# A change to a kernel

A Trainium2 kernel in raw Bass. Each change is traced through the code before it is run; then its result is given, and at the end why.

## The inputs

From the reference program:

~~~python
kernel_name = 'mk_gnn_ffn_d1_gnn_r32_d83b63'
~~~

The reference program's inputs, by name, type and shape:

~~~text
x: float32 [3125, 256]
src: int32 [53125]
dst: int32 [53125]
L0_gnn_W1: float32 [256, 256]
L0_gnn_b1: float32 [256]
L0_gnn_W2: float32 [256, 256]
L0_gnn_b2: float32 [256]
L0_gnn_W_ih: float32 [768, 256]
L0_gnn_b_ih: float32 [768]
L0_gnn_W_hh: float32 [768, 256]
L0_gnn_b_hh: float32 [768]
L0_ffn_Wg: float32 [256, 8]
L0_ffn_bg: float32 [8]
L0_ffn_bias: float32 [8]
L0_ffn_W1: float32 [8, 256, 512]
L0_ffn_b1: float32 [8, 512]
L0_ffn_W2: float32 [8, 512, 256]
L0_ffn_b2: float32 [8, 256]
~~~

## The kernel

This version passes the check below. Parts that the changes do not touch are left out, as marked.

~~~python
from contextlib import ExitStack
from math import prod
import concourse.bass as bass
from concourse import mybir
F32 = mybir.dt.float32
F32R = mybir.dt.float32r
F16 = mybir.dt.float16
F8 = mybir.dt.float8e4
I32 = mybir.dt.int32
U16 = mybir.dt.uint16
U32 = mybir.dt.uint32
ALU = mybir.AluOpType
ACT = mybir.ActivationFunctionType
AX = mybir.AxisListType
P = 128
N = 3125
D = 256
E = 53125
STEPS = 6
DT = D // P
NT = (N + P - 1) // P
# ... lines 22 to 31 left out
SW = 16
NSL = (N + SW - 1) // SW
GROUP = 28
RING = 2
DEEP = 4
NSL = (NSL + GROUP - 1) // GROUP * GROUP
TURNS = NSL // GROUP
ACOLS = NSL * SW
KEY = 512
NCH = (E + P - 1) // P
BE = P // 2
NB = (E + BE - 1) // BE
CG = (NB + P - 1) // P
CB = (CG + 1) // 2 * P
SLOTS = 3
TURN_SLOTS = GROUP * SLOTS
# ... lines 48 to 53 stand in the diff
assert TURNS == NW
USES = (NT + 1) // 2
USE_WIN = [max(w for w in range(NW) if WIN_T0[w] <= min(2 * u + 1, NT - 1)) for u in range(USES)]
FUSED_WIN = [max(w for w in range(NW) if FUSED_COL[w] <= min(2 * u + 1, NT - 1) * P + P - 1) for u in range(USES)]
EARLY = sum(max(USE_WIN[u], FUSED_WIN[u]) < NW - 1 for u in range(USES))
assert EARLY == 10 and USES == 13
RELU_BUILD = 9
TWIN = P // 2
TWIN_COL = (NT - 1) * P
assert TAIL <= TWIN
# ... lines 64 to 82 left out
def gnn_ffn(nc, x, src, dst, W1, b1, W2, b2, W_ih, b_ih, W_hh, b_hh, Wg, bg, bias, F1, fb1, F2, fb2, out):
    stack = ExitStack()
    with stack:
        sems = {}
        def sem(name):
            if name not in sems:
                sems[name] = stack.enter_context(nc.semaphore(name))
            return sems[name]
        used = [0]
        def allocator(scope):
            start = used[0]
            def give_back():
                used[0] = start
            scope.callback(give_back)
            def allocate(name, shape, dt):
                width = {F32: 4, F32R: 4, I32: 4, U32: 4, F16: 2, U16: 2, F8: 1}[dt]
                used[0] += (prod(shape[1:]) * width + 31) // 32 * 32
                return scope.enter_context(nc.sbuf_tensor(name, shape, dt))
            return allocate
        def skip_to(allocate, name, offset):
            if used[0] < offset:
                allocate(name, [P, (offset - used[0]) // 4], F32)
        sb = allocator(stack)
        bank = [stack.enter_context(nc.psum_tensor(f"bank{i}", [P, 512], F32)) for i in range(8)]
        ident = sb("ident", [P, P], F32)
        slow_flag = sb("slow_flag", [1, 1], I32)
        at_state = used[0]
        gnn = ExitStack()
        gb = allocator(gnn)
        x_hi = gb("x_hi", [P, DT, NPAD], F16)
        x_lo = gb("x_lo", [P, DT, NPAD], F16)
        w1t = [gb(f"w1t_{p}", [P, DT, D], F16) for p in ("hi", "lo")]
        wct = [gb(f"wct_{p}", [P, DT, G3], F16) for p in ("hi", "lo")]
        wht = [gb(f"wht_{p}", [P, DT, G3], F16) for p in ("hi", "lo")]
        b1_all = gb("b1_all", [P, 1, D], F32)
        ones_h = gb("ones_h", [P, P], F16)
# ... lines 119 to 124 left out
        prep = ExitStack()
        pp = allocator(prep)
        xa = pp("xa", [P, NT, D], F32)
# ... lines 128 to 132 left out
        e_src = pp("e_src", [P, CG, P], I32)
        e_dst = pp("e_dst", [P, CG, P], I32)
        e_f = [pp(f"e_f{i}", [P, CG, P], F32) for i in range(3)]
        lim = pp("lim", [P, 2, CG], F32)
        wcn = pp("wcn", [P, GT, D], F32)
        e_tmp = pp("e_tmp", [P, CG, P], I32)
        prep.close()
        at_adj = used[0]
        adj_scope = ExitStack()
        planes_scope = ExitStack()
        planes = allocator(planes_scope)("planes", [P, 2, NT, 512], F16)
        planes_scope.close()
        adj = allocator(adj_scope)("adj", [P, NT, ACOLS], F8)
        edge_scope = ExitStack()
# ... lines 147 to 154 stand in the diff
        edge_scope.close()
        steps = ExitStack()
        ss = allocator(steps)
# ... lines 158 to 169 stand in the diff
        row_t = bb("row_t", [P, CB], F32)
        slot_id = bb("slot_id", [P, SLOTS], F32)
        part_id = bb("part_id", [P, CG], F32)
        slot_key = bb("slot_key", [P, NSL, SLOTS], F32)
        slot_row = bb("slot_row", [P, NSL, SLOTS], F32)
        turn_row = bb("turn_row", [P, TURN_SLOTS, 2], F16)
        deg_key = bb("deg_key", [P, NSL * SLOTS, 2], F16)
        deg_keyi = bb("deg_keyi", [P, NSL * SLOTS], I32)
        deg_hot = bb("deg_hot", [P, GROUP, SLOTS, SW], F16)
        iota_key = bb("iota_key", [P, NT * SW], F16)
        iota_row = bb("iota_row", [P, P], F16)
        slice_off = bb("slice_off", [P, NSL], F32)
        hot_key = [bb(f"hot_key{s}", [P, NT * SW], F16) for s in range(DEEP * SLOTS)]
        hot_row = [bb(f"hot_row{s}", [P, 2, SLOTS, P], F16) for s in range(2)]
        stage = [bb(f"stage{i}", [P, NT, 2 * SW], F8) for i in range(2)]
        over = bb("over", [P, NSL], F32)
        fill_rows = bb("fill_rows", [P, TT, ROW], F32)
        bound_row = bb("bound_row", [1, 2 * 2 * P], I32)
        bound = bb("bound", [P, 2, 2], I32)
        slice_id = bb("slice_id", [P, 2], F32)
        bnd = bb("bnd", [P, 2, 2], F32)
        small = bb("small", [P, 16], F32)
        smalli = bb("smalli", [P, 16], I32)
        b1_rows = bb("b1_rows", [P, D], F16)
        b1_col = bb("b1_col", [P, DT], F32)
        b2_col = bb("b2_col", [P, DT], F32)
        bih_col = bb("bih_col", [P, GT], F32)
        bhh_col = bb("bhh_col", [P, GT], F32)
        col_diag = bb("col_diag", [P, 2 * DT, P], F32)
        peak = bb("peak", [P, 2, GT], F32)
        gate_mul = bb("gate_mul", [P, 2, GT], F32)
# ... lines 201 to 206 stand in the diff
        bs.close()
        x_end = [m[:, NW % 2].rearrange("p t n -> p (t n)").bitcast(F32) for m in (m_hi, m_lo)]
        late = ExitStack()
        lb = allocator(late)
        x1 = lb("x1", [P, NT, D], F32)
        x2_rows = [lb(f"x2_rows{i}", [P, n, ROW], F32) for i, n in enumerate((4, 4, WIN_TILES[-1]))]
        top = lb("top", [P, 2, NT], F32)
        mv2 = lb("mv2", [P, NT, 2], F32)
        rstd2 = lb("rstd2", [P, NT], F32)
# ... lines 216 to 221 left out
        all_ones = lb("all_ones", [P, P], F16)
        before = lb("before", [P, P], F16)
# ... lines 224 to 236 left out
        chosen = lb("chosen", [P, 4, NX], F16)
# ... lines 238 to 240 left out
        split_scope = ExitStack()
        sp_b = allocator(split_scope)
        raw = [x2_rows[i][:].rearrange("p t d -> p (t d)")[:, 0:HID] for i in range(2)]
        pair = sp_b("pair", [P, 2, HID], F32R)
        split_scope.close()
        x2t = lb("x2t", [P, DT, 512], F32)
        late.close()
        steps.close()
        adj_scope.close()
        gnn.close()
        ffn = ExitStack()
        fb = allocator(ffn)
# ... lines 253 to 277 left out
        assert used[0] <= at_build
        ffn.close()
# ... lines 280 to 285 left out
        plane_dram = [nc.dram_tensor(f"plane_scratch{i}", (P, NT, ACOLS), F16, kind="Internal").ap() for i in range(2)]
        started = nc.dram_tensor("started", (TT, NX), F32, kind="Internal").ap()
        x_kept = [nc.dram_tensor(f"x_kept{i}", (P, DT * NPAD), F16, kind="Internal").ap() for i in range(2)]
# ... lines 289 to 291 left out
        EXACT_STORED = 32 * NSL + 1
# ... lines 293 to 316 left out
        def _(sp):
            sp.wait_ge(sem("edges_clear"), 2)
            whole = NB - 2
# ... lines 320 to 328 left out
            last = E - (NB - 1) * BE
# ... lines 330 to 338 left out
            sp.dma_start(xa[:, 0:NT - 1, :], x[0:(NT - 1) * P, :].rearrange("(t p) d -> p t d", p=P)).then_inc(sem("x_in"), 16)
            sp.dma_start(xa[0:TAIL, NT - 1, :], x[(NT - 1) * P:N, :]).then_inc(sem("x_in"), 16)
# ... lines 341 to 347 left out
            sp.wait_ge(sem("bound_col"), 1)
            sp.dma_start(bound_dram.rearrange("(t p) b -> p t b", p=P), bound[:]).then_inc(sem("bound_out"), 16)
# ... lines 350 to 356 left out
            with sp.If(slow > 0):
                with sp.Fori(0, NSL) as sl:
                    c0 = sp.snap(sl * SW)
                    sp.wait_ge(sem("exact_split"), sl + 1)
                    for i in range(2):
                        sp.dma_start(plane_dram[i][:, :, bass.ds(c0, SW)], exact_part[i][:].rearrange("p (q c) -> p q c", c=SW))\
# ... lines 363 to 411 left out
        def _(pool):
# ... lines 413 to 419 left out
            pool.memset(xa[:, NT - 1, :], 0.0).then_inc(sem("xa_clear"), 1)
# ... lines 421 to 424 left out
            pool.iota(block_id[:], [[1, CG * P]], base=0, channel_multiplier=0, allow_small_or_imprecise_dtypes=True).then_inc(sem("iotas"), 1)
            pool.iota(slice_id[:], [[P, 2]], base=0, channel_multiplier=1, allow_small_or_imprecise_dtypes=True).then_inc(sem("iotas"), 1)
            pool.iota(iota_key[:], [[1, NT * SW]], base=0, channel_multiplier=0, allow_small_or_imprecise_dtypes=True).then_inc(sem("iotas"), 1)
            pool.iota(iota_row[:], [[1, P]], base=0, channel_multiplier=0, allow_small_or_imprecise_dtypes=True).then_inc(sem("iotas"), 1)
            pool.iota(slice_off[:], [[KEY, NSL]], base=0, channel_multiplier=0, allow_small_or_imprecise_dtypes=True).then_inc(sem("iotas"), 1)
            pool.iota(slot_id[:], [[2, SLOTS]], base=0, channel_multiplier=0, allow_small_or_imprecise_dtypes=True).then_inc(sem("iotas"), 1)
            pool.iota(part_id[:], [[P, CG]], base=0, channel_multiplier=1, allow_small_or_imprecise_dtypes=True).then_inc(sem("iotas"), 1)
# ... lines 432 to 434 left out
            pool.tensor_tensor(rstd[:], rstd[:], expo[:], ALU.pow).then_inc(sem("rstd_ready"), 1)
            for p in range(NSL // 2):
                pool.wait_ge(sem("stage_full"), 2 * p + 2)
                pool.tensor_copy(adj[:].bitcast(U32)[:, :, p * (2 * SW // 4):(p + 1) * (2 * SW // 4)], stage[p % 2][:].bitcast(U32)).then_inc(sem("stage_free"), 1)
            slow = read_slow_flag(pool)
            with pool.If(slow > 0):
                with pool.Fori(0, NSL) as sl:
                    pool.wait_ge(sem("exact_hi"), sl + 2)
                    pool.tensor_tensor(exact_part[1][:], exact_sum[:], exact_part[0][:], ALU.subtract).then_inc(sem("exact_split"), 1)
# ... lines 444 to 467 left out
            for c in range(CHUNKS):
# ... lines 469 to 476 left out
                pool.tensor_tensor(pair[:, 1, :], raw[c % 2], pair[:, 0, :].bitcast(F32), ALU.subtract).then_inc(sem("chunk_lo"), 1)
# ... lines 478 to 483 left out
            def scale(w):
# ... lines 485 to 497 left out
            scale(0)
            for w in range(1, NW):
                scale(w)
# ... lines 501 to 523 left out
        def _(dve):
            chain = [0]
            def link(ins):
                chain[0] += 1
                ins.then_inc(sem("dve_prep"), 1)
                dve.wait_ge(sem("dve_prep"), chain[0])
            v = nc.vector
            dve.wait_ge(sem("edges"), 16 * 12)
            link(v.tensor_scalar(e_tmp[:], e_dst[:], -SW, (KEY // SW).bit_length() - 1, ALU.bitwise_and, ALU.arith_shift_left))
            link(v.scalar_tensor_tensor(e_tmp[:], e_dst[:], SW - 1, e_tmp[:], ALU.bitwise_and, ALU.bitwise_or))
            link(v.tensor_copy(e_f[2][:], e_dst[:]))
            link(v.tensor_scalar(e_dst[:], e_src[:], 127, None, ALU.bitwise_and))
            link(v.tensor_copy(e_f[1][:], e_dst[:]))
            link(v.tensor_scalar(e_src[:], e_src[:], -P, (P // SW).bit_length() - 1, ALU.bitwise_and, ALU.arith_shift_right))
            link(v.tensor_tensor(e_tmp[:], e_tmp[:], e_src[:], ALU.bitwise_or))
            v.tensor_copy(e_f[0][:], e_tmp[:]).then_inc(sem("keys"), 1)
            v.tensor_reduce(lim[:, 0, :], e_f[2][:, :, 0:BE], AX.X, ALU.min).then_inc(sem("lims"), 1)
            v.tensor_reduce(lim[:, 1, :], e_f[2][:, :, 0:BE], AX.X, ALU.max).then_inc(sem("lims"), 1)
            dve.wait_ge(sem("lims"), 2)
            dve.wait_ge(sem("ident_ready"), 1)
            for m in range(2):
# ... lines 545 to 577 stand in the diff
            dve.wait_ge(sem("first_b"), 1)
            link(v.tensor_tensor(slot_key[:], bank[3][:, 0:NSL].rearrange("p (n a) -> p n a", a=1).broadcast_to([P, NSL, SLOTS]),
                                 slot_id[:].rearrange("p (a s) -> p a s", a=1).broadcast_to([P, NSL, SLOTS]), ALU.add))
            for g in range(CG):
                last = v.tensor_scalar(picked[:, g, :], slot_key[:].rearrange("p n s -> p (n s)"), part_id[:, g:g + 1], None, ALU.is_equal)
            last.then_inc(sem("picked"), 1)
            dve.wait_ge(sem("x_in"), 32)
            for t in range(NT):
                last = v.bn_stats(st[:, t, :], xa[:, t, :])
            link(last)
            for t in range(NT):
                last = v.bn_aggr(mv[:, t, :], st[:, t, :])
            link(last)
            v.tensor_scalar(rstd[:], mv[:, :, 1], 1e-5, XS ** -2, ALU.add, ALU.mult).then_inc(sem("var_ready"), 1)
            dve.wait_ge(inputs, INPUTS)
            for t in range(DT):
                link(v.tensor_reduce(small[:, t:t + 1], w1n[:, t, :], AX.X, ALU.add, apply_absolute_value=True))
            link(v.tensor_reduce(small[:, 2:4], b1_col[:].rearrange("p (t a) -> p t a", a=1), AX.X, ALU.add, apply_absolute_value=True))
            link(v.scalar_tensor_tensor(small[:, 4:6], small[:, 0:2], 16.0, small[:, 2:4], ALU.mult, ALU.add))
            link(v.tensor_scalar(smalli[:, 0:2], small[:, 4:6].bitcast(I32), 0xFF << 23, None, ALU.bitwise_and))
            link(v.tensor_scalar(smalli[:, 0:2], smalli[:, 0:2], float(20 << 23), None, ALU.max))
            link(v.tensor_scalar(smalli[:, 2:4], smalli[:, 0:2], -1.0, float(264 << 23), ALU.mult, ALU.add))
            link(v.tensor_scalar(smalli[:, 4:6], smalli[:, 0:2], float(-((14 - DEG_BITS) << 23)), None, ALU.add))
            sc = smalli[:].bitcast(F32)
            for t in range(DT):
                v.tensor_scalar(w1n[:, t, :], w1n[:, t, :], sc[:, 2 + t:3 + t], None, ALU.mult)
                link(v.tensor_scalar(small[:, 6 + t:7 + t], b1_col[:, t:t + 1], sc[:, 2 + t:3 + t], XS, ALU.mult, ALU.mult))
# ... lines 605 to 610 stand in the diff
            v.tensor_reduce(peak[:, 0, :], whn[:], AX.X, ALU.max, apply_absolute_value=True).then_inc(sem("w1_scaled"), 1)
            v.tensor_tensor(gate_bias[:, 0:4], bih_col[:, 0:4], bhh_col[:, 0:4], ALU.add)
            v.tensor_copy(gate_bias[:, 4:6], bih_col[:, 4:6])
            dve.wait_ge(sem("slot_sums"), 1)
            half_n = NSL // 2
            for h in range(2):
                v.tensor_tensor(slot_key[:, h * half_n:(h + 1) * half_n, :], bank[2 + h][:, 0:half_n * SLOTS].rearrange("p (n s) -> p n s", s=SLOTS),
                                slice_off[:, h * half_n:(h + 1) * half_n].rearrange("p (n a) -> p n a", a=1).broadcast_to([P, half_n, SLOTS]), ALU.subtract)
            for h in range(2):
                last = v.tensor_copy(slot_row[:, h * half_n:(h + 1) * half_n, :], bank[h][:, 0:half_n * SLOTS].rearrange("p (n s) -> p n s", s=SLOTS))
            link(last)
            link(v.tensor_copy(deg_keyi[:], slot_key[:].rearrange("p n s -> p (n s)")))
            link(v.tensor_scalar(deg_keyi[:], deg_keyi[:], ~(KEY - SW), None, ALU.bitwise_and))
            v.tensor_scalar(deg_key[:], deg_keyi[:].rearrange("p (n a) -> p n a", a=1).broadcast_to([P, NSL * SLOTS, 2]), float(KEY), -1.0, ALU.min, ALU.max).then_inc(sem("slot_tables"), 1)
            def state_part(u):
                m = min(2, NT - 2 * u) * P
                dve.wait_ge(sem("xt_hi"), u + 1)
                ins = v.tensor_tensor(x_lo[:, :, 2 * P * u:2 * P * u + m],
                                      bank[2 + u % 2][:, 0:DT * m].rearrange("p (t n) -> p t n", t=DT),
                                      x_hi[:, :, 2 * P * u:2 * P * u + m], ALU.subtract) if u < USES - 1 else None
                for h in range(2 if u == USES - 1 else 0):
                    c0 = TWIN_COL + h * TWIN
                    ins = v.tensor_tensor(x_lo[:, :, c0:c0 + TWIN],
# ... lines 634 to 643 stand in the diff
            v.tensor_copy(b1_all[:, 0, :], bank[5][:, 0:D])
            link(v.tensor_copy(b1_rows[32:33, :], bank[5][32:33, 0:D]))
            v.tensor_tensor(b1_rows[32:33, :], bank[5][32:33, 0:D], b1_rows[32:33, :], ALU.subtract).then_inc(sem("b1_done"), 1)
            dve.wait_ge(sem("w_hi"), 1)
            v.tensor_tensor(w1t[1][:], bank[4][:].rearrange("p (t j) -> p t j", t=DT), w1t[0][:], ALU.subtract).then_inc(sem("w_lo"), 1)
            for u in range(X_EARLY):
                state_part(u)
            for c in range(3):
                dve.wait_ge(sem("wc_sums"), c + 1)
                last = v.tensor_reduce(peak[:, 1, 2 * c:2 * c + 2], bank[4 + c][:].rearrange("p (o j) -> p o j", o=2), AX.X, ALU.max, apply_absolute_value=True)
# ... lines 654 to 656 left out
            link(v.tensor_scalar(peak[:, 0, :].bitcast(I32), peak[:, 0, :].bitcast(I32), float(101 << 23), None, ALU.max))
            v.tensor_scalar(gate_mul[:, 0, :].bitcast(I32), peak[:, 0, :].bitcast(I32), -1.0, float(268 << 23), ALU.mult, ALU.add)
            v.tensor_scalar(gate_mul[:, 1, :].bitcast(I32), peak[:, 0, :].bitcast(I32), -1.0, float(264 << 23), ALU.mult, ALU.add)
            link(v.tensor_scalar(gate_unit[:].bitcast(I32), peak[:, 0, :].bitcast(I32), float(-(14 << 23)), None, ALU.add))
# ... lines 661 to 668 left out
            for i, wt in enumerate((wht, wct)):
                for j in range(4):
                    t, c = j // 2, j % 2
                    dve.wait_ge(sem("w_hi"), 2 + 4 * i + j)
                    v.tensor_tensor(wt[1][:, t, c * 384:(c + 1) * 384], bank[4 * i + j % 2][:, 0:384],
                                    wt[0][:, t, c * 384:(c + 1) * 384], ALU.subtract).then_inc(sem("w_lo"), 1)
                    if X_EARLY + 4 * i + j < USES:
                        state_part(X_EARLY + 4 * i + j)
            def relu_lo(g, u, again="", first=False):
                m = min(2, NT - 2 * u)
                dve.wait_ge(sem(again + "relu_hi"), g + 1)
                if u == USES - 1:
                    twin = r_hi[TWIN:P, NT - 1, :]
                    v.scalar_tensor_tensor(twin, bank[4 + u % 4 if first else 2 + u % 2][TWIN:P, 0:D], 0.0, twin, ALU.max, ALU.subtract)\
                     .then_inc(sem(again + "relu_lo"), 1)
                    return
                v.scalar_tensor_tensor(r_lo[:, 2 * u:2 * u + m, :].rearrange("p t d -> p (t d)"), bank[4 + u % 4 if first else 2 + u % 2][:, 0:m * D], 0.0,
                                       r_hi[:, 2 * u:2 * u + m, :].rearrange("p t d -> p (t d)"), ALU.max, ALU.subtract)\
                 .then_inc(sem(again + "relu_lo"), 1)
            def msg_lo(s, w, f, again=""):
                n, c0 = columns_of(s, w, again)
                dve.wait_ge(sem(again + "msg_hi"), half(s, w, f) + 1)
                v.scalar_tensor_tensor(m_lo[:, w % 2, f, 0:n], bank[f][:, 0:n], msg_unit[:, 0:1], m_hi[:, w % 2, f, 0:n], ALU.mult, ALU.subtract)\
# ... lines 692 to 736 left out
            def state_lo(s, w, again=""):
                n, c0 = columns_of(s, w, again)
                dve.wait_ge(sem(again + "state_hi"), NW * s + w + 1)
                ins = v.tensor_tensor(x_lo[:, :, c0:c0 + n], x_new[:, :, 0:n], x_hi[:, :, c0:c0 + n], ALU.subtract)
                if w == NW - 1:
                    m = c0 + n - TWIN_COL
                    ins = v.tensor_tensor(x_lo[:, :, TWIN_COL + TWIN:TWIN_COL + TWIN + m], x_new[:, :, n - m:n],
                                          x_hi[:, :, TWIN_COL + TWIN:TWIN_COL + TWIN + m], ALU.subtract)
                ins.then_inc(sem(again + "state_lo"), 1)
            def step_end(s):
# ... lines 747 to 754 left out
                    gate_op(s, NW - 1, 0, k)
                relu_lo(g + 6, 6)
                relu_lo(g + 7, 7)
                for k in range(5, GATE_OPS):
                    gate_op(s, NW - 1, 0, k)
                gate_op(s, NW - 1, 1, 0)
                relu_lo(g + 8, 8)
                relu_lo(g + 9, 9)
# ... lines 763 to 768 stand in the diff
                    if g:
                        dve.wait_ge(sem("hots_full"), g)
                    v.tensor_copy(turn_row[:], slot_row[:, g:g + GROUP, :].rearrange("p n (s a) -> p (n s) a", a=1).broadcast_to([P, TURN_SLOTS, 2])).then_inc(sem("turn_row"), 1)
                    dve.wait_ge(sem("turn_row"), i + 1)
                if g >= DEEP:
                    dve.wait_ge(sem("slice_full"), g - DEEP + (1 if b % 2 else 2))
                if b == GROUP // 2:
                    if i:
                        dve.wait_ge(sem("deg_sum"), i)
                    v.tensor_tensor(deg_hot[:].rearrange("p b s (c two) -> p (b s) c two", two=2),
                                    iota_row[:, 0:SW].rearrange("p (a c two) -> p a c two", a=1, two=2).broadcast_to([P, TURN_SLOTS, SW // 2, 2]),
                                    deg_key[:, i * TURN_SLOTS:(i + 1) * TURN_SLOTS, :].rearrange("p n (a two) -> p n a two", a=1)
                                    .broadcast_to([P, TURN_SLOTS, SW // 2, 2]), ALU.is_equal).then_inc(sem("deg_hot"), 1)
                if b % 2 == 0:
                    v.tensor_tensor(hot_row[b // 2 % 2][:].rearrange("p b s (r two) -> p (b s) r two", two=2),
                                    iota_row[:].rearrange("p (a r two) -> p a r two", a=1, two=2).broadcast_to([P, 2 * SLOTS, P // 2, 2]),
                                    turn_row[:, b * SLOTS:(b + 2) * SLOTS, :].rearrange("p n (a two) -> p n a two", a=1)
                                    .broadcast_to([P, 2 * SLOTS, P // 2, 2]), ALU.is_equal)
                for s in range(SLOTS):
                    k = (b % DEEP) * SLOTS + s
                    last = v.tensor_scalar(hot_key[k][:], iota_key[:], slot_key[:, g, s:s + 1], None, ALU.is_equal)
                last.then_inc(sem("hots_full"), 1)
            def beside(w, b):
                if w == -1 and b % 3 == 1 and b >= 4:
# ... lines 793 to 798 stand in the diff
                    msg_lo(FIRST, w - 1, 1)
                if w >= 2 and b == 3:
                    state_lo(FIRST, w - 2)
                if w >= 0 and b == 17:
                    msg_lo(FIRST, w, 0)
                for f, places in enumerate(((6, 8, 9, 10, 10, 13, 13, 14, 14), (18, 20, 21, 22, 22, 25, 25, 26, 26))):
                    if w >= 1 and b in places:
                        for k in range(GATE_OPS):
                            if places[k] == b:
                                gate_op(FIRST, w - 1, f, k)
            dve.wait_ge(sem("slot_tables"), 1)
            v.memset(small[:, 0:1], 0.0).then_inc(sem("gate_ops"), LEAD)
            for g in range(NSL):
# ... lines 812 to 820 left out
            dve.wait_ge(sem("stage_full"), NSL)
            link(v.tensor_reduce(more[:, SL_T:SL_T + 1], over[:], AX.X, ALU.max))
            link(v.tensor_scalar(more[:, SL_T:SL_T + 1], more[:, SL_T:SL_T + 1], -float(EXACT8), None, ALU.add))
            link(v.tensor_reduce(more[:, SL_T + 1:SL_T + 2], more[:, 0:SL_T + 1], AX.X, ALU.max))
            v.tensor_scalar(more[:, SL_T + 1:SL_T + 2], more[:, SL_T + 1:SL_T + 2], 0.0, None, ALU.max).then_inc(sem("more"), 1)
# ... lines 826 to 835 left out
            with dve.If(slow > 0):
# ... lines 837 to 839 left out
                with dve.Fori(0, NSL) as sl:
                    first = dve.value_load(bound_row[0:1, bass.ds(2 * sl, 1)], min_val=0, max_val=NCH)
                    end = dve.value_load(bound_row[0:1, bass.ds(2 * sl + 1, 1)], min_val=0, max_val=NCH)
                    with dve.If(end > first):
                        with dve.Fori(first, end) as c:
                            dve.wait_ge(sem("chunk_used"), dve.snap(taken) + 1)
                            v.tensor_scalar(hot_row[0][:, 0, 0, :], iota_row[:], row_t[:, bass.ds(c, 1)], None, ALU.is_equal)
                            v.tensor_scalar(hot_key[0][:], iota_key[:], slice_off[:, bass.ds(sl, 1)], key_t[:, bass.ds(c, 1)],
# ... lines 848 to 859 left out
                slow_link(v.tensor_reduce(small[:, 0:1], degree[:, 0:N], AX.X, ALU.max))
                slow_link(v.tensor_scalar(smalli[:, 0:1], small[:, 0:1].bitcast(I32), 0xFF << 23, None, ALU.bitwise_and))
                slow_link(v.tensor_scalar(smalli[:, 0:1], smalli[:, 0:1], -1.0, float(253 << 23), ALU.mult, ALU.add))
                slow_link(v.tensor_scalar(msg_unit[:].bitcast(I32), smalli[:, 0:1], float((127 - DEG_BITS) << 23), None, ALU.min))
                slow_link(v.tensor_scalar(small[:, 0:1], msg_unit[:], 2.0 ** DEG_BITS, None, ALU.mult))
                slow_link(v.tensor_scalar(smalli[:, 0:1], small[:, 0:1].bitcast(I32), -1.0, float(254 << 23), ALU.mult, ALU.add))
                for i in range(2):
                    v.tensor_scalar(wht[i][:], wht[i][:], small[:, 0:1], None, ALU.mult)
                v.tensor_scalar(deg_w[:], deg_w[:], small[:, 0:1], None, ALU.mult)
                v.tensor_scalar(hn_bias[:], hn_bias[:], small[:, 0:1], None, ALU.mult)
                slow_link(v.tensor_scalar(gate_unit[:], gate_unit[:], smalli[:, 0:1].bitcast(F32), None, ALU.mult))
                v.memset(small[:, 1:2], 0.0).then_inc(sem("re_gate_ops"), LEAD)
# ... lines 872 to 886 left out
            v.memset(small[:, 0:1], 0.0).then_inc(sem("build_over"), 1)
# ... lines 888 to 903 left out
            def normalise(w):
                t0, nt, x2 = WIN_T0[w], WIN_TILES[w], x2_rows[own(w)]
                for j in range((nt + 1) // 2):
                    t, m = t0 + 2 * j, min(2, nt - 2 * j)
                    n = TAIL if t == NT - 1 else P
                    dve.wait_ge(sem("rows"), rows_before(w) + j + 1)
                    xs = x1[0:n, t:t + m, :].rearrange("p t d -> p (t d)")
                    v.scalar_tensor_tensor(xs, bank[tail_bank(w) + j][0:n, 0:m * D], 1.0 / XS, xs, ALU.mult, ALU.add).then_inc(sem("x1_sum"), 1)
                dve.wait_ge(sem("x1_sum"), rows_before(w + 1))
                for k in range(nt):
                    last = v.bn_stats(st2[:, k, :], x1[:, t0 + k, :])
                link(last)
                for k in range(nt):
                    last = v.bn_aggr(mv2[:, t0 + k, :], st2[:, k, :])
                link(last)
                v.tensor_scalar(rstd2[:, t0:t0 + nt], mv2[:, t0:t0 + nt, 1], 1e-5, None, ALU.add).then_inc(sem("var2"), 1)
                if 2 <= w < NW - 1:
                    dve.wait_ge(sem(f"scattered{own(w)}"), scattered_by(w - 2))
                v.tensor_copy(x2[:, 0:nt, D], token[:, t0:t0 + nt])
                dve.wait_ge(sem("rstd2"), w + 1)
                for k in range(nt):
                    last = v.tensor_scalar(x2[:, k, 0:D], x1[:, t0 + k, :], mv2[:, t0 + k, 0:1], rstd2[:, t0 + k:t0 + k + 1], ALU.subtract, ALU.mult)
                last.then_inc(sem("x2_norm"), 1)
            def choose(w):
# ... lines 928 to 931 left out
                for k in range(2):
                    first = x2_rows[own(w)][:, 0:nt, D + 1] if k == 0 else second_id[:, 0:nt]
                    link(v.tensor_reduce(top[:, k, t0:t0 + nt], lg, AX.X, ALU.max))
                    link(v.tensor_tensor(c, lg, over_experts(top[:, k, t0:t0 + nt], nt), ALU.is_equal))
                    link(v.scalar_tensor_tensor(c, c, float(-NX), eid_far[:, 0:nt, :], ALU.mult, ALU.add))
                    link(v.tensor_reduce(first, c, AX.X, ALU.min))
# ... lines 938 to 943 left out
                v.tensor_tensor(x2_rows[own(w)][:, 0:nt, D + 2], top[:, 1, t0:t0 + nt], top[:, 0, t0:t0 + nt], ALU.subtract).then_inc(sem("diff_kept"), 1)
            def place(w):
# ... lines 946 to 953 left out
                link(v.tensor_reduce(slot_f[:, :, 0:nt], slot_at[:, :, 0:nt, :], AX.X, ALU.add))
# ... lines 955 to 961 left out
            v.tensor_scalar(eid_far[:], eid[:], float(NX), None, ALU.add)
# ... lines 963 to 968 left out
            for w in range(1, NW):
                msg_lo(LAST, w, 0)
                if w >= 2:
                    normalise(w - 2)
# ... lines 973 to 980 left out
            normalise(NW - 2)
            gates(LAST, NW - 1, 1)
            choose(NW - 2)
            normalise(NW - 1)
# ... lines 985 to 988 left out
            link(v.tensor_tensor(tiles_f[:], filled[:], base[:], ALU.subtract))
            link(v.tensor_scalar(tiles_f[:], tiles_f[:], float(TILE - 1), float(TILE), ALU.add, ALU.max))
            link(v.tensor_copy(tiles_i[:], tiles_f[:]))
            v.tensor_scalar(tiles_of[:], tiles_i[:], TILE.bit_length() - 1, None, ALU.arith_shift_right).then_inc(sem("tiles_of"), 1)
            def split_tile(n):
                kept = meta[:, bass.ds(n, 1), :, :].rearrange("p a j c -> p (a j) c")
                dve.wait_ge(sem("tile_hi"), n + 1)
                v.tensor_tensor(xt_lo[:].rearrange("p t n -> p (t n)"), bank[4][:], xt_hi[:].bitcast(F32).rearrange("p t n -> p (t n)"), ALU.subtract)\
# ... lines 997 to 999 left out
            def hidden_lo(n):
                for h in range(HT):
                    dve.wait_ge(sem("h_hi"), HT * n + (h + 1))
                    v.tensor_tensor(h_lo[:, h, :], act_h[:, h, :], h_hi[:, h, :].bitcast(F32), ALU.subtract).then_inc(sem("h_lo"), 1)
            def output(e, n):
# ... lines 1005 to 1012 left out
                v.scalar_tensor_tensor(share[:], meta_now[:, :, 1], float(e), meta_now[:, :, 2], ALU.is_equal, ALU.max).then_inc(sem("dest_part"), 1)
# ... lines 1014 to 1046 left out
        @block.scalar
        def _(act):
            a = nc.scalar
            def state_part(u):
                m = min(2, NT - 2 * u) * P
                act.wait_ge(sem("xt"), u + 1)
                xt = bank[2 + u % 2][:, 0:DT * m].rearrange("p (t n) -> p t n", t=DT)
                if u < USES - 1:
                    a.activation(x_hi[:, :, 2 * P * u:2 * P * u + m], xt, ACT.Copy).then_inc(sem("xt_hi"), 1)
# ... lines 1056 to 1067 stand in the diff
                for j in range(4):
                    t, c = j // 2, j % 2
                    act.wait_ge(sem("w_tr"), 7 + 4 * i + j)
                    a.activation(wt[0][:, t, c * 384:(c + 1) * 384], bank[4 * i + j % 2][:, 0:384], ACT.Copy).then_inc(sem("w_hi"), 1)
                    if X_EARLY + 4 * i + j < USES:
                        state_part(X_EARLY + 4 * i + j)
            def relu_hi(g, u, again="", first=False):
                m = min(2, NT - 2 * u)
                act.wait_ge(sem(again + "relu_sums"), g + 1)
                a.activation(r_hi[:, 2 * u:2 * u + m, :].rearrange("p t d -> p (t d)"), bank[4 + u % 4 if first else 2 + u % 2][:, 0:m * D], ACT.Relu)\
                 .then_inc(sem(again + "relu_hi"), 1)
            def msg_hi(s, w, f, again=""):
                n, c0 = columns_of(s, w, again)
                act.wait_ge(sem(again + "msg_sums"), half(s, w, f) + 1)
                a.activation(m_hi[:, w % 2, f, 0:n], bank[f][:, 0:n], ACT.Copy, scale=msg_unit[:, 0:1]).then_inc(sem(again + "msg_hi"), 1)
            def gate_act(s, w, f, k, again=""):
# ... lines 1084 to 1086 left out
                if k == 0:
                    a.activation(gate_a[:, 0:n], gate_a[:, 0:n], ACT.Sigmoid, bias=gate_bias[:, f:f + 1], scale=gate_unit[:, f:f + 1]).then_inc(acts, 1)
                elif k == 1:
                    a.activation(gate_z[:, 0:n], gate_z[:, 0:n], ACT.Sigmoid, bias=gate_bias[:, 2 + f:3 + f], scale=gate_unit[:, 2 + f:3 + f]).then_inc(acts, 1)
                else:
                    a.activation(gate_a[:, 0:n], gate_a[:, 0:n], ACT.Tanh, bias=gate_bias[:, 4 + f:5 + f], scale=gate_unit[:, 4 + f:5 + f]).then_inc(acts, 1)
# ... lines 1093 to 1095 left out
            def state_hi(s, w, again=""):
                n, c0 = columns_of(s, w, again)
                act.wait_ge(sem(again + "gate_ops"), half(s, w, 2) * GATE_OPS + LEAD)
                ins = a.activation(x_hi[:, :, c0:c0 + n], x_new[:, :, 0:n], ACT.Copy)
                if w == NW - 1:
                    m = c0 + n - TWIN_COL
                    ins = a.activation(x_hi[:, :, TWIN_COL + TWIN:TWIN_COL + TWIN + m], x_new[:, :, n - m:n], ACT.Copy)
                ins.then_inc(sem(again + "state_hi"), 1)
            def b1_fill(t, u):
# ... lines 1105 to 1109 left out
                a.activation(bank[2 + u % 2][:, 0:m * D].rearrange("p (k d) -> p k d", d=D), b1_all[:].broadcast_to([P, m, D]), ACT.Copy)\
# ... lines 1111 to 1139 left out
            def evict(g):
# ... lines 1141 to 1144 left out
                a.activation(stage[g // 2 % 2][:, :, (b % 2) * SW:(b % 2 + 1) * SW], bank[2 + (g + i) % RING][:, 0:NT * SW].rearrange("p (q c) -> p q c", c=SW),
                             ACT.Copy, saturate=False, accum_out=over[:, g:g + 1]).then_inc(sem("stage_full"), 1)
                if b == GROUP - 1:
                    act.wait_ge(sem("deg_sum"), i + 1)
                    a.activation(degree[:, i * TURN_COLS:(i + 1) * TURN_COLS], bank[2 + (g + 1 + i) % RING][:, 0:TURN_COLS], ACT.Copy).then_inc(sem("deg_done"), 1)
# ... lines 1150 to 1163 left out
            for g in range(NSL):
# ... lines 1165 to 1178 left out
            with act.If(slow > 0):
                with act.Fori(0, NSL) as sl:
                    act.wait_ge(sem("exact_full"), sl + 1)
                    act.wait_ge(sem("exact_stored"), 32 * sl + 1)
                    a.activation(exact_sum[:], bank[0][:, 0:NT * SW], ACT.Copy)
                    a.activation(exact_part[0][:], bank[0][:, 0:NT * SW], ACT.Copy).then_inc(sem("exact_hi"), 1)
# ... lines 1185 to 1204 left out
            act.wait_ge(sem("stage_free"), NSL // 2)
# ... lines 1206 to 1210 left out
            act.dma_start(bg_b[:, 1, :], bias.rearrange("(a e) -> a e", a=1).broadcast_to([P, NX])).then_inc(sem("gate_in"), 16)
# ... lines 1212 to 1229 left out
            def x2_columns(w):
# ... lines 1231 to 1234 left out
                for f in range(DT):
                    last = a.activation(x2t[:, f, 0:n], bank[tail_bank(w) + f][:, 0:n], ACT.Copy)
# ... lines 1237 to 1259 left out
            def tile_hi(n):
                act.wait_ge(sem("turned"), n + 2)
                a.activation(exp_now[:], slot_x[:, :, D + 2], ACT.Exp)
                a.activation(xt_hi[:].rearrange("p t n -> p (t n)"), bank[4][:], ACT.Copy).then_inc(sem("tile_hi"), 1)
            def hidden(e, n):
                for h in range(HT):
                    act.wait_ge(sem("h_lo"), HT * n + (h + 1))
                    act.wait_ge(sem("h_sums"), HT * n + (h + 1))
                    a.activation(act_h[:, h, :], bank[h][:, 0:TILE], ACT.Relu, bias=hid_bias[:, e * HT + h:e * HT + h + 1]).then_inc(sem("h_act"), 1)
            def hidden_hi(n):
                for h in range(HT):
                    act.wait_ge(sem("h_act"), HT * n + (HT + h + 1))
                    act.wait_ge(sem("y_part"), HT * n + (h + 1))
                    a.activation(h_hi[:, h, :], act_h[:, h, :], ACT.Copy).then_inc(sem("h_hi"), 1)
# ... lines 1274 to 1297 left out
        def _(pe):
# ... lines 1299 to 1301 left out
            for i in range(2):
                for g in range(2 * CB // P):
                    src_ = min(g, CG - 1)
                    last = nc.tensor.transpose(bank[2 * i + g // 4][:, g % 4 * P:(g % 4 + 1) * P], e_f[i][:, src_, :], ident[:])
            last.then_inc(sem("keys_t"), 1)
            pe.wait_ge(sem("diags"), 1)
            pe.wait_ge(sem("ones_ready"), 1)
            for m in range(2):
                for g in range(CG):
                    last = mm(bank[4 + 2 * m + g // 4][:, g % 4 * P:(g % 4 + 1) * P], ones_f[:], diag[:, m, g, :], start=True, stop=True)
            last.then_inc(sem("lims_b"), 1)
            pe.wait_ge(sem("first_diag"), 1)
            pe.wait_ge(sem("edge_table"), 1)
            for t in range(SL_T):
                last = mm(bank[3][:, t * P:(t + 1) * P], ones_f[:], diag[:, 0, t, :], start=True, stop=True)
            last.then_inc(sem("first_b"), 1)
            pe.wait_ge(sem("picked"), 1)
            half_n = NSL // 2 * SLOTS
            for i in range(2):
                for h in range(2):
                    for g in range(CG):
                        last = mm(bank[(2 - 2 * i) + h][:, 0:half_n], e_f[i][:, g, :], picked[:, g, h * half_n:(h + 1) * half_n],
                                  start=g == 0, stop=g == CG - 1)
            last.then_inc(sem("slot_sums"), 1)
            def state_part(u):
                m = min(2, NT - 2 * u)
                pe.wait_ge(sem("x_norm"), 2 * u + m)
                if u >= 2:
                    pe.wait_ge(sem("xt_lo"), u - 1)
                for t in range(DT):
                    for k in range(m):
                        last = nc.tensor.transpose(bank[2 + u % 2][:, (t * m + k) * P:(t * m + k + 1) * P],
                                                   xa[:, 2 * u + k, t * P:(t + 1) * P], ident[:])
# ... lines 1335 to 1350 left out
            pe.wait_ge(sem("slot_tables"), 1)
            for u in range(X_EARLY):
                state_part(u)
            pe.wait_ge(sem("wit_ready"), 4)
            pe.wait_ge(sem("b1_done"), 1)
            pe.wait_ge(sem("w_lo"), 1)
            for c in range(3):
                for o in range(2):
                    for m in range(DT):
# ... lines 1360 to 1366 stand in the diff
            last.then_inc(sem("deg_w"), 1)
            pe.wait_ge(sem("edge_table"), 1)
            for i, (wn, ready) in enumerate(((whn, "wh_scaled"), (wcn, "wc_scaled"))):
                for j in range(4):
                    t, c = j // 2, j % 2
                    pe.wait_ge(sem(ready), 3)
                    if j >= 2:
                        pe.wait_ge(sem("w_lo"), 4 * i + j)
                    for o in range(3):
# ... lines 1376 to 1467 left out
            def slice_sums(g):
# ... lines 1469 to 1471 left out
                for s in range(SLOTS):
                    k = (b % DEEP) * SLOTS + s
                    last = mm(bank[2 + (g + i) % RING][:, 0:NT * SW], hot_row[b // 2 % 2][:, b % 2, s, :], hot_key[k][:], start=s == 0, stop=s == SLOTS - 1)
                last.then_inc(sem("slice_full"), 1)
            def degree_sums(i):
# ... lines 1477 to 1479 left out
                for s in range(SLOTS):
                    last = mm(bank[2 + item % RING][:, 0:TURN_COLS], ones_h[:], deg_hot[:, :, s, :], start=s == 0, stop=s == SLOTS - 1)
# ... lines 1482 to 1494 left out
            for g in range(NSL):
# ... lines 1496 to 1500 left out
            pe.wait_ge(sem("stage_full"), NSL)
# ... lines 1502 to 1508 left out
            pe.wait_ge(sem("more"), 1)
            mm(bank[0][0:1, 0:1], more[:, SL_T + 1:SL_T + 2], ones_f[:, 0:1], start=True, stop=True).then_inc(sem("slow_sum"), 1)
            step_end(FIRST, SECOND)
            slow = read_slow_flag(pe)
            with pe.If(slow > 0):
# ... lines 1514 to 1520 left out
                with pe.Fori(0, NSL) as sl:
# ... lines 1522 to 1524 left out
                    mm(bank[0][:, 0:NT * SW], ones_h[:], hot_key[1][:], start=True, stop=True, skip_group_check=True)
                    with pe.If(end > first):
                        with pe.Fori(first, end) as c:
                            pe.wait_ge(sem("chunk_hot"), pe.snap(taken) + 1)
                            mm(bank[0][:, 0:NT * SW], hot_row[0][:, 0, 0, :], hot_key[0][:], start=False, stop=True, skip_group_check=True)\
# ... lines 1530 to 1703 left out
_INS = ["x", "src", "dst"] + ["L0_gnn_" + n for n in ("W1", "b1", "W2", "b2", "W_ih", "b_ih", "W_hh", "b_hh")] \
    + ["L0_ffn_" + n for n in ("Wg", "bg", "bias", "W1", "b1", "W2", "b2")]
# ... lines 1706 to 1719 left out
~~~

## The check

Each version is built for the chip and then run in the instruction-level simulator with its race detector on. The run must end, and the outputs must be finite and agree with the reference within bounds. A version can fail by a data race, a semaphore race, a deadlock, NaN or inf, wrong values, a read of memory that it has not written, or a refusal by the build. The simulator fills memory that was never written with NaN and refuses most reads of bytes that still belong to an earlier tile.

## Change 1, to the kernel above

~~~diff
--- before.py
+++ after.py
@@ -48,6 +48,7 @@
 SL_T = (NSL + P - 1) // P
 EXACT8 = 16
 X_EARLY = 6
+X_FIRST = 12
 TURN_COLS = GROUP * SW
 FUSED_COL = [w * TURN_COLS for w in range(NW)]
 FUSED_LEN = [min(TURN_COLS, N + N % 2 - c) for c in FUSED_COL]
@@ -147,8 +148,6 @@
         eb = allocator(edge_scope)
         diag = eb("diag", [P, 2, CG, P], F32)
         lim_b = eb("lim_b", [P, 2, CG * P], F32)
-        block_id = eb("block_id", [P, CG * P], F32)
-        mask = eb("mask", [P, CG * P], F32)
         picked = eb("picked", [P, CG, NSL * SLOTS], F32)
         exact_sum = eb("exact_sum", [P, NT * SW], F32)
         exact_part = [eb(f"exact_part{i}", [P, NT * SW], F16) for i in range(2)]
@@ -158,12 +157,19 @@
         r_hi = ss("r_hi", [P, NT, D], F16)
         r_lo = ss("r_lo", [P, NT, D], F16)
         at_messages = used[0]
+        bounds_scope = ExitStack()
+        ob = allocator(bounds_scope)
+        block_id = ob("block_id", [P, CG * P], F32)
+        mask = [ob(f"mask{t}", [P, CG * P], F32) for t in range(SL_T)]
+        bounds_end = used[0]
+        bounds_scope.close()
         m_hi = ss("m_hi", [P, 2, DT, 512], F16)
         m_lo = ss("m_lo", [P, 2, DT, 512], F16)
         gate_a = ss("gate_a", [P, 512], F32)
         gate_z = ss("gate_z", [P, 512], F32)
         x_new = ss("x_new", [P, DT, 512], F32)
         at_build = used[0]
+        assert bounds_end <= at_build
         bs = ExitStack()
         bb = allocator(bs)
         key_t = bb("key_t", [P, CB], F32)
@@ -201,6 +207,7 @@
         st = bb("st", [P, NT, 6], F32)
         mv = bb("mv", [P, NT, 2], F32)
         rstd = bb("rstd", [P, NT], F32)
+        shift = bb("shift", [P, NT], F32)
         expo = bb("expo", [P, NT], F32)
         ones_f = bb("ones_f", [P, P], F32)
         more = bb("more", [P, SL_T + 2], F32)
@@ -545,33 +552,22 @@
                 for g in range(CG):
                     last = v.tensor_scalar(diag[:, m, g, :], ident[:], lim[:, m, g:g + 1], None, ALU.mult)
             last.then_inc(sem("diags"), 1)
-            dve.wait_ge(sem("keys_t"), 1)
-            for i, table in ((0, key_t), (1, row_t)):
-                for h in range(2):
-                    last = v.tensor_copy(table[:, h * 2 * P:(h + 1) * 2 * P], bank[2 * i + h][:].rearrange("p (c two) -> p c two", two=2)[:, :, 0])
-            last.then_inc(sem("edge_table"), 1)
             dve.wait_ge(sem("lims_b"), 1)
-            for m in range(2):
-                for h in range(2):
-                    n = min(4, CG - 4 * h) * P
-                    last = v.tensor_copy(lim_b[:, m, h * 512:h * 512 + n], bank[4 + 2 * m + h][:, 0:n])
+            for h in range(2):
+                n = min(4, CG - 4 * h) * P
+                last = v.tensor_copy(lim_b[:, 0, h * 512:h * 512 + n], bank[4 + h][:, 0:n])
             link(last)
             dve.wait_ge(sem("iotas"), 7)
             for t in range(2):
                 link(v.tensor_scalar(small[:, 0:1], slice_id[:, t:t + 1], float(SW), float(SW - 1), ALU.mult, ALU.add))
                 link(v.tensor_scalar(small[:, 1:2], slice_id[:, t:t + 1], float(SW), None, ALU.mult))
-                link(v.tensor_scalar(mask[:, 0:NB], lim_b[:, 0, 0:NB], small[:, 0:1], None, ALU.is_le))
-                link(v.scalar_tensor_tensor(mask[:, 0:NB], lim_b[:, 1, 0:NB], small[:, 1:2], mask[:, 0:NB], ALU.is_ge, ALU.mult))
-                link(v.scalar_tensor_tensor(e_f[2][:].rearrange("p g e -> p (g e)")[:, 0:NB], block_id[:, 0:NB], float(-NB), mask[:, 0:NB], ALU.add, ALU.mult))
+                link(v.tensor_scalar(mask[t][:, 0:NB], lim_b[:, 0, 0:NB], small[:, 0:1], None, ALU.is_le))
+                if t == 0:
+                    dve.wait_ge(sem("lim_high"), 1)
+                link(v.scalar_tensor_tensor(mask[t][:, 0:NB], lim_b[:, 1, 0:NB], small[:, 1:2], mask[t][:, 0:NB], ALU.is_ge, ALU.mult))
+                link(v.scalar_tensor_tensor(e_f[2][:].rearrange("p g e -> p (g e)")[:, 0:NB], block_id[:, 0:NB], float(-NB), mask[t][:, 0:NB], ALU.add, ALU.mult))
                 link(v.tensor_reduce(small[:, 2:3], e_f[2][:].rearrange("p g e -> p (g e)")[:, 0:NB], AX.X, ALU.min))
-                link(v.scalar_tensor_tensor(e_f[2][:].rearrange("p g e -> p (g e)")[:, 0:NB], block_id[:, 0:NB], 1.0, mask[:, 0:NB], ALU.add, ALU.mult))
-                link(v.tensor_reduce(bnd[:, t, 1:2], e_f[2][:].rearrange("p g e -> p (g e)")[:, 0:NB], AX.X, ALU.max))
                 link(v.tensor_scalar(bnd[:, t, 0:1], small[:, 2:3], float(NB), None, ALU.add))
-            link(v.tensor_copy(bound[:], bnd[:]))
-            link(v.tensor_scalar(bound[:, :, 1], bound[:, :, 1], 1, None, ALU.add))
-            v.tensor_scalar(bound[:], bound[:], 1, None, ALU.arith_shift_right).then_inc(sem("bound_col"), 1)
-            for t in range(SL_T):
-                link(v.scalar_tensor_tensor(more[:, t:t + 1], bnd[:, t, 1:2], float(-2 * SLOTS), bnd[:, t, 0:1], ALU.add, ALU.subtract))
             for t in range(SL_T):
                 last = v.tensor_scalar(diag[:, 0, t, :], ident[:], bnd[:, t, 0:1], None, ALU.mult)
             last.then_inc(sem("first_diag"), 1)
@@ -605,6 +601,8 @@
             for t in range(DT):
                 v.tensor_scalar(col_diag[:, t, :], ident[:], small[:, 6 + t:7 + t], None, ALU.mult)
                 v.tensor_scalar(col_diag[:, DT + t, :], ident[:], sc[:, 4 + t:5 + t], None, ALU.mult)
+            dve.wait_ge(sem("rstd_ready"), 1)
+            v.scalar_tensor_tensor(shift[:], mv[:, :, 0], -1.0, rstd[:], ALU.mult, ALU.mult).then_inc(sem("shift_ready"), 1)
             v.memset(ones_h[:], 1.0)
             v.memset(msg_unit[:], 2.0 ** -DEG_BITS)
             link(v.memset(b1_rows[:], 0.0))
@@ -634,10 +632,6 @@
                                           bank[2 + u % 2][:, 0:DT * m].rearrange("p (t n) -> p t n", t=DT)[:, :, 0:TWIN],
                                           x_hi[:, :, c0:c0 + TWIN], ALU.subtract)
                 ins.then_inc(*((sem("xt_lo"), 1) if u < USES - 1 else (sem("state_lo"), NW)))
-            dve.wait_ge(sem("rstd_ready"), 1)
-            for t in range(NT):
-                v.tensor_scalar(xa[:, t, :], xa[:, t, :], mv[:, t, 0:1], rstd[:, t:t + 1], ALU.subtract, ALU.mult)\
-                 .then_inc(sem("x_norm"), 1)
             dve.wait_ge(sem("w_tr"), 2)
             link(v.tensor_tensor(w2n[:], w2n[:], bank[5][:, D:2 * D].rearrange("p (a j) -> p a j", a=1).broadcast_to([P, DT, D]), ALU.mult))
             v.tensor_copy(b1_rows[0:1, :], bank[5][0:1, 0:D])
@@ -763,6 +757,15 @@
                 for k in range(1, GATE_OPS):
                     gate_op(s, NW - 1, 1, k)
                 state_lo(s, NW - 1)
+            def last_block(t):
+                link(v.scalar_tensor_tensor(mask[t][:, 0:NB], block_id[:, 0:NB], 1.0, mask[t][:, 0:NB], ALU.add, ALU.mult))
+                link(v.tensor_reduce(bnd[:, t, 1:2], mask[t][:, 0:NB], AX.X, ALU.max))
+            def bounds():
+                link(v.tensor_copy(bound[:], bnd[:]))
+                link(v.tensor_scalar(bound[:, :, 1], bound[:, :, 1], 1, None, ALU.add))
+                v.tensor_scalar(bound[:], bound[:], 1, None, ALU.arith_shift_right).then_inc(sem("bound_col"), 1)
+                for t in range(SL_T):
+                    link(v.scalar_tensor_tensor(more[:, t:t + 1], bnd[:, t, 1:2], float(-2 * SLOTS), bnd[:, t, 0:1], ALU.add, ALU.subtract))
             def hots(g):
                 i, b = divmod(g, GROUP)
                 if b == 0:
@@ -793,6 +796,10 @@
                     relu_lo(b // 3 - 1, b // 3 - 1, first=True)
                 if w == 0 and b == 0:
                     relu_lo(RELU_BUILD - 1, RELU_BUILD - 1, first=True)
+                if w == 0 and b in (11, 12):
+                    last_block(b - 11)
+                if w == 0 and b == 13:
+                    bounds()
                 if w == 0 and b in (4, 6, 8, 10):
                     relu_lo(RELU_BUILD + b // 2 - 2, RELU_BUILD + b // 2 - 2, first=True)
                 if w >= 1 and b == 2:
@@ -1056,12 +1063,29 @@
                 else:
                     a.activation(x_hi[:, :, TWIN_COL:TWIN_COL + TWIN], xt[:, :, 0:TWIN], ACT.Copy)
                     a.activation(x_hi[:, :, TWIN_COL + TWIN:NPAD], xt[:, :, 0:TWIN], ACT.Copy).then_inc(sem("xt_hi"), 1)
+            act.wait_ge(sem("keys_t"), 1)
+            for i, table in ((0, key_t), (1, row_t)):
+                for h in range(2):
+                    last = a.activation(table[:, h * 2 * P:(h + 1) * 2 * P], bank[2 * i + h][:].rearrange("p (c two) -> p c two", two=2)[:, :, 0], ACT.Copy)
+            last.then_inc(sem("edge_table"), 1)
+            act.wait_ge(sem("lims_b"), 1)
+            for h in range(2):
+                n = min(4, CG - 4 * h) * P
+                last = a.activation(lim_b[:, 1, h * 512:h * 512 + n], bank[6 + h][:, 0:n], ACT.Copy)
+            last.then_inc(sem("lim_high"), 1)
+            def normalise(t):
+                a.activation(xa[:, t, :], xa[:, t, :], ACT.Identity, bias=shift[:, t:t + 1], scale=rstd[:, t:t + 1]).then_inc(sem("x_norm"), 1)
+            act.wait_ge(sem("shift_ready"), 1)
+            for t in range(X_FIRST):
+                normalise(t)
             act.wait_ge(sem("w_tr"), 1)
             a.activation(w1t[0][:], bank[4][:].rearrange("p (t j) -> p t j", t=DT), ACT.Copy).then_inc(sem("w_hi"), 1)
             for j in range(4):
                 t, c = j // 2, j % 2
                 act.wait_ge(sem("w_tr"), 3 + j)
                 a.activation(wit[:, t, c * 384:(c + 1) * 384], bank[6 + j % 2][:, 0:384], ACT.Copy).then_inc(sem("wit_ready"), 1)
+            for t in range(X_FIRST, NT):
+                normalise(t)
             for u in range(X_EARLY):
                 state_part(u)
             for i, wt in enumerate((wht, wct)):
@@ -1360,7 +1384,6 @@
                         last = mm(bank[4 + c][:, o * D:(o + 1) * D], wit[:, m, (2 * c + o) * P:(2 * c + o + 1) * P], w2n[:, m, :],
                                   start=o == 0 and m == 0, stop=True, skip_group_check=True)
                 last.then_inc(sem("wc_sums"), 1)
-            pe.wait_ge(sem("bound_col"), 1)
             for o in range(GT):
                 for t in range(DT):
                     last = mm(bank[7][:, o:o + 1], wit[:, t, o * P:(o + 1) * P], b2_col[:, t:t + 1], start=t == 0, stop=t == DT - 1)
~~~

### Trace

1. The diff, in order.
 - Constants: `X_FIRST = 12`.
 - `edge_scope`: loses `block_id` and `mask`, so `picked`, `exact_sum`, `exact_part` move down by 7168 bytes.
 - `bounds_scope`: `block_id`, `mask[0..1]` laid over `m_hi` onward, with an assert.
 - `bb`: new `shift` [P, NT].
 - Vector prep: table copies and the `lim_b[:, 1]` copy leave; `mask[t]`; a wait on `lim_high`; the upper bound, `bound` and `more` leave.
 - Vector: `shift` computed, `shift_ready`; normalisation of `xa` removed.
 - Vector: `last_block`, `bounds` added, called at w == 0, b 11, 12, 13.
 - Scalar: `edge_table`, `lim_high` copies; `normalise(t)` for 0..11, then 12..24.
 - Tensor: `pe.wait_ge(sem("bound_col"), 1)` removed.

2. Sizes. E = 53125, BE = 64: NB = 831, CG = 7, CG*P = 896, one f32 row 3584 B. NSL = 196, SL_T = 2, so `mask` has two entries and `for t in range(2)` fits. `bounds_scope` takes 10752 B; `m_hi` 4096, `m_lo` 4096, `gate_a` 2048, `gate_z` 2048, `x_new` 4096 give 16384, so the assert holds.

3. Does the new place collide with `edge_scope`? Both start chains at the end of `adj`. `diag` 7168 + `lim_b` 7168 = 14336; `picked` is 7*588*4 = 16464, ending at 30800. `r_hi` + `r_lo` are 25600, so `at_messages` is at 25600. `picked` therefore covers `block_id` (25600 to 29184) and the first 1616 B of `mask[0]` (29184 to 32768). `mask[1]` begins at 32768, clear of `picked`.

4. Consequence. The early reads of `block_id` and `mask` are all linked and come before the `picked` writes, so `bnd[:, t, 0]` is right. Then `picked` overwrites `block_id` with zeros and ones. `last_block` later computes (0 or 1, plus 1) times a 0/1 mask: `bnd[:, t, 1]` is at most 2 instead of the last block plus one. This is a real fault in the data.

5. Who consumes it? `bound` goes to `bound_dram` and `bound_row`, whose printed readers are `value_load`s inside `dve.If(slow > 0)`. `more` becomes `bnd1 - 6 - bnd0`, now at most 2 - 6, never positive. With destinations in order, a slice holds about 16*17 = 272 edges; more than six blocks of 64 needs at least 322 edges, about three deviations out, so the right `more` is also not positive and the fast path is taken either way. The input definition is not printed in full; a kernel built around three slots per slice suggests ordered edges. On that path nothing finite or NaN from this fault reaches an output.

6. Is the overlay itself a race? `picked` is read by the tensor engine up to `slot_sums`, which the vector queue waits for before `slot_tables`, long before `last_block` writes `mask[0]`. The pool's `block_id` iota is covered by the `iotas` wait of 7. All bytes were written, and all overlays are static addresses fixed before the first instruction, as in many other places of this kernel.

7. `m_hi` is written by `msg_hi(0, 0, 0)`. Could that pass `last_block` at b 11, 12? The message sums need every relu tile, and `relu_lo(12)` is issued at b == 10. `msg_lo(FIRST, 0, 0)` is at b == 17, and each slice sum needs the `hots_full` of its slice, which the vector queue issues in slice order. If the message sums finish at b of about 13 or later they follow `last_block`. The tensor lines placing them are left out. Gates, which write `gate_a`, begin at w >= 1, safe for `mask[1]`.

8. Banks 0 to 3: the scalar engine reads them after `keys_t`; the tensor engine waits for `edge_table` before writing bank 3 and, in order after it, banks 0 to 3 for the slot sums. The tables are f32 copies from PSUM to SBUF, legal there.

9. Banks 6, 7: read by scalar for `lim_b[:, 1]`, while vector reads 4, 5: separate banks. The vector waits for `lim_high` before `first_diag`, and the tensor engine waits for `first_diag` before later writes. The removed `bound_col` wait preceded the bank 7 column sums; bank 7's later reader is the `wit` copy, and `pe.wait_ge(sem("wit_ready"), 4)` stands earlier. That closes the removal.

10. Normalisation: `rstd` carries XS, `shift = -mean*rstd`, and scale*x + bias is the same value. The Trainium skill's ScalarE page allows per-partition scale and bias operands. `shift_ready` follows the vector's wait on `rstd_ready` and the last `bn_stats` read of `xa`, so the in-place write is ordered. The padded rows stay finite: variance 0 plus 1e-5.

11. Deadlock? Vector waits `lim_high`; scalar needs only `keys_t` and `lims_b`, and `lims_b` needs `diags`, issued earlier by vector. Scalar then waits `shift_ready`, which needs `first_b` (needs `edge_table`, already given). Tensor `state_part(5)` needs `x_norm` 12, exactly X_FIRST, and tiles 12..24 come after the `wit` copies and before scalar's own `state_part`. `rstd_ready` moved earlier on vector, but `var_ready` is issued before it. No cycle in printed lines.

12. SP now blocks at `bound_col` until w == 0, b == 13. Lines 350 to 356 are left out; the printed lines after them are the slow path, decided after all 196 slices. No printed vector wait before slice 41 depends on SP past that point.

13. `link` inside `last_block` and `bounds` uses the same counted chain in issue order, so each wait has one meaning. `more[:, 0:2]` is written well before the final reduction. `shift` costs 128 B.

14. Weighing: the overlay of `picked` on `block_id` corrupts the upper bounds, certain on every run, but only the fallback uses them. If the checked inputs take the fallback, wrong values follow. For ordered inputs the forecast is a pass; the riskiest new access is `last_block` on `m_hi` bytes, closed by the `hots_full` order as far as printed.

Verdict before the run: it passes the check (chance of passing: 66 in 100).

### Result

The version read memory that it had not written, or went out of bounds.

~~~text
RuntimeError: Attempt to read data for sbuf tensor block_id (id: 48) accessed memory that's potentially conflicting with
  - picked (line 101, 
~~~

## Trying a fix

Steps 3 and 4 found the fault: `picked` overwrites the live `block_id`. The message's id 48 belongs to `block_id`; its line 101 is the allocator's return, reported for `picked`; the rest is cut. `bounds_scope` must start above `picked`, which overlaps both `block_id` and `mask[0]`.

~~~diff
--- before.py
+++ after.py
@@ -150,4 +150,5 @@
         lim_b = eb("lim_b", [P, 2, CG * P], F32)
         picked = eb("picked", [P, CG, NSL * SLOTS], F32)
+        picked_end = used[0]
         exact_sum = eb("exact_sum", [P, NT * SW], F32)
         exact_part = [eb(f"exact_part{i}", [P, NT * SW], F16) for i in range(2)]
@@ -160,4 +161,5 @@
         bounds_scope = ExitStack()
         ob = allocator(bounds_scope)
+        skip_to(ob, "below_bounds", picked_end)
         block_id = ob("block_id", [P, CG * P], F32)
         mask = [ob(f"mask{t}", [P, CG * P], F32) for t in range(SL_T)]
~~~

With rounding, `picked` ends at 30816, so the three rows end at 41568, under `at_build` at 41984. They leave `m_hi` and now overlap `m_lo`, the gate tiles and `x_new`. The printed `msg_lo` starts at b == 17 and gates at w >= 1, after b == 13. The remaining risks are a left-out early writer of `x_new` and a wait on the later `bound_col` in left-out lines; a pass is more likely. Chance of passing: 82 in 100.

The patched version passed the check.

The pass confirms that `block_id` and `mask` above `picked` cure the fault; the patched version was not run on a chip. Every part of the change stays, and only the unused gap below the new start is skipped. Of the left-out lines the pass shows only that this check found no conflict on these inputs; it does not prove that the fallback, whose `exact_sum` and `exact_part` now share bytes with `block_id`, is sound.

## Why change 1 failed

The deciding rule is the stated check: most reads of bytes that still belong to another tensor are refused. The message names the pair; that the refused read is the one in `last_block`, which the change places after the `picked` writes, is likely. Before the change one scope kept the tensors apart, and the upper bound was taken before `picked` was written.

By the code, as long as `msg_hi` has not yet written there, a chip would compute a wrong `bound` and values in `more[:, 0:SL_T]` that can never be positive, silently disabling that guard; the `over` column of `more` can still call the fallback, and whether an output changes depends on the data. Not run.

The trace in hindsight. Steps 3 and 4 found the cause. Step 5 then asked only whether an output changes, and step 14 forecast a pass. Neither tested the read against the check's own sentence, that the simulator "refuses most reads of bytes that still belong to an earlier tile"; the overwritten `block_id` read in `last_block` is such a read whatever its value feeds. Step 6 showed order between accesses, which does not restore ownership.

Step 5's "not positive" and "either way" were too strong: they rest on a likelihood, not a proof (322 edges, about three deviations out, is the least count that can reach seven blocks, and there are 196 slices), and ordered edges were assumed. Step 14's "only the fallback uses them" is false: `more`, which helps decide on every run whether the fallback is taken, is computed from the same upper bounds.

Step 7 left `msg_hi` writing `m_hi` over `block_id` unsettled, yet step 14 called it closed and named it the riskiest access, in place of the read of bytes that `picked` had taken. In the patched version nothing of `block_id` or `mask` lies in `m_hi` (25600 to 29696); `block_id` meets `m_lo` and `gate_a`, and `msg_lo(FIRST, w, 0)` follows at b 17 on the same queue.

To carry over. When a change re-places a buffer over another scope or moves one of its reads later, compare its byte range with every tensor written between the buffer's own last write and that read. Most stale reads there fail this check even if no output uses their value.
